# A change to a kernel

A Trainium2 kernel in raw Bass. Each change is traced through the code before it is run; then its result is given, and at the end why.

## The inputs

The reference program's inputs, by name, type and shape:

~~~text
x: float32 [32, 64, 128]
ctx_1024: float32 [32, 1601, 128]
L0_xattn_qkv_w: float32 [384, 128]
L0_xattn_qkv_b: float32 [384]
L0_xattn_sa_out_w: float32 [128, 128]
L0_xattn_sa_out_b: float32 [128]
L0_xattn_in_proj_w: float32 [384, 128]
L0_xattn_in_proj_b: float32 [384]
L0_xattn_mha_out_w: float32 [128, 128]
L0_xattn_mha_out_b: float32 [128]
L0_xattn_lin1_w: float32 [512, 128]
L0_xattn_lin1_b: float32 [512]
L0_xattn_lin2_w: float32 [128, 512]
L0_xattn_lin2_b: float32 [128]
L0_xattn_ln1_g: float32 [128]
L0_xattn_ln1_b: float32 [128]
L0_xattn_ln2_g: float32 [128]
L0_xattn_ln2_b: float32 [128]
L0_xattn_ln3_g: float32 [128]
L0_xattn_ln3_b: float32 [128]
L0_attn_wq: float32 [128, 128]
L0_attn_w_down: float32 [128, 64]
L0_attn_wk_up: float32 [64, 128]
L0_attn_wv_up: float32 [64, 128]
L0_attn_wo: float32 [128, 128]
L0_ffn_gate_weight: float32 [32, 128]
L0_ffn_e_score_correction_bias: float32 [32]
L0_ffn_experts_gate_up: float32 [32, 128, 128]
L0_ffn_experts_down: float32 [32, 128, 64]
L0_ffn_shared_gate_w: float32 [128, 128]
L0_ffn_shared_up_w: float32 [128, 128]
L0_ffn_shared_down_w: float32 [128, 128]
L1_xattn_W_Q: float32 [128, 128]
L1_xattn_b_Q: float32 [128]
L1_xattn_W_K: float32 [128, 128]
L1_xattn_b_K: float32 [128]
L1_xattn_W_V: float32 [128, 128]
L1_xattn_b_V: float32 [128]
L1_xattn_W_O: float32 [128, 128]
L1_xattn_b_O: float32 [128]
L1_attn_Wq: float32 [128, 128]
L1_attn_bq: float32 [128]
L1_attn_Wk: float32 [128, 128]
L1_attn_bk: float32 [128]
L1_attn_Wv: float32 [128, 128]
L1_attn_bv: float32 [128]
L1_attn_Wo: float32 [128, 128]
L1_attn_bo: float32 [128]
L1_attn_Ws1: float32 [128, 64]
L1_attn_bs1: float32 [64]
L1_attn_Ws2: float32 [64, 1]
L1_attn_bs2: float32 [1]
L1_ffn_W_in: float32 [2040, 128]
L1_ffn_b_in: float32 [2040]
L1_ffn_W_out: float32 [128, 2040]
~~~

## The kernel

This version passes the check below. Parts that the changes do not touch are left out, as marked.

~~~python
from contextlib import ExitStack
import numpy as np
import concourse.bass as bass
from concourse import mybir
ALU = mybir.AluOpType
ACT = mybir.ActivationFunctionType
AX = mybir.AxisListType
F32 = mybir.dt.float32
BF16 = mybir.dt.bfloat16
B, S, D, NK = 32, 64, 128, 1601
N = B * S
CH = 512
NC = N // CH
# ... lines 14 to 33 left out
class Attention:
# ... lines 35 to 75 left out
    def number_jobs(self):
# ... lines 77 to 87 left out
        for b, kind, n in ((0, "K", 4), (0, "V", 4), (1, "K", 4), (0, "M", len(self.mjobs)), (0, "R", 1)):
# ... lines 89 to 97 left out
    def emptied_by(self, job):
        return {"K": ["act", "dve"], "V": ["act"], "M": ["dve"], "R": ["act", "dve"] if self.halved else ["act"]}[job[1]]
    def banks(self, job):
        first = 8 - self.work_banks
        return sorted(first + at % self.work_banks for at in self.job_at[job])
# ... lines 103 to 109 left out
AHEAD = {"M": 1, "R": 1, "V": 1, "K": 2}
# ... lines 111 to 134 left out
B_COLS = _o
# ... lines 136 to 139 left out
def kernel_body(nc, xT, ctxT, wpack, bpack, experts, picks, trees, outT):
    ctx = ExitStack()
    with ctx:
# ... lines 143 to 149 left out
        ps = ctx.enter_context(nc.psum_tensor("ps", [128, 8, 512], F32))
        W = sb("W", [128, W_COLS], F32)
        WB = sb("WB", [128, B_COLS], BF16)
# ... lines 153 to 163 left out
        KSA = KST[:, :, :, :].rearrange("p a g k -> p (a g k)")[:, 0:4 * N].rearrange("p (g n) -> p g n", g=4)
# ... lines 165 to 176 left out
        DEC = sb("DEC", [128, 2, CH], BF16)
# ... lines 178 to 181 left out
        def wb(name, rows=128):
            o, n = B_AT[name]
            return WB[0:rows, o:o + n]
# ... lines 185 to 187 left out
        def ck(t, c):
            return t[:, c * CH:(c + 1) * CH]
# ... lines 190 to 203 left out
        def layernorm(role, eng, call, src, dst, ready, gain=None, shift=None, banks_ready=None):
# ... lines 205 to 245 left out
            if role == "pe":
                pe_centre(0)
                pe_centre(1)
                if banks_ready is not None:
                    eng.wait_ge(*banks_ready)
                pe_variance(0)
                pe_centre(2)
                pe_variance(1)
                pe_centre(3)
                pe_variance(2)
                pe_spread(0)
                pe_variance(3)
                for c in range(1, NC):
                    pe_spread(c)
            if role == "act":
                nc.scalar.activation(WARM[:, :], epst[:, :], ACT.Sqrt)
                act_square(0)
                act_square(1)
                act_deviation(0)
                act_square(2)
                act_deviation(1)
                act_square(3)
                act_deviation(2)
                act_deviation(3)
                if gain is not None:
                    for c in range(NC):
                        act_shift(c)
            if role == "dve":
                dve_centred(0)
                dve_centred(1)
                dve_reciprocal(0)
                dve_centred(2)
                dve_reciprocal(1)
                dve_centred(3)
                dve_reciprocal(2)
                dve_scale(0)
                dve_reciprocal(3)
                for c in range(1, NC):
                    dve_scale(c)
            return out_s, n + 1
        def split_rows(role, eng, call, done, stacked, kind, by_act):
            stacked_s = sem(f"stacked_{kind}")
            if role in ("sp", "act"):
                eng.wait_ge(done[0], done[1] + NC - 1)
                for g in by_act if role == "act" else [g for g in range(4) if g not in by_act]:
                    for p, part in enumerate((0, 0, 1)):
                        eng.dma_start(stacked[32 * p:32 * p + 32, g, :],
                                      HLQ[32 * g:32 * g + 32, part, :]).then_inc(stacked_s, 16)
            return stacked_s, (call + 1) * 12 * 16
        def split_halves(role, eng, call, done, stacked, kind, by_act=()):
            stacked_s = sem(f"halves_{kind}")
            parts, order = (HLQ, (0, 0, 1)) if kind == "q" else (HL, (0, 1, 0))
            if role == "sp" or role == "act" and by_act:
                eng.wait_ge(done[0], done[1] + NC - 1)
                for g in by_act if role == "act" else [g for g in range(4) if g not in by_act]:
                    for h in range(2):
                        row, c0 = 64 * h, 32 * g + 16 * h
                        if kind == "q":
                            pair = parts[c0:c0 + 16, 0:1, :].broadcast_to([16, 2, N])
                        else:
                            pair = parts[c0:c0 + 16, :, :]
                        eng.dma_start(stacked[row:row + 32, g, :], pair).then_inc(stacked_s, 16)
                        eng.dma_start(stacked[row + 34:row + 50, g, :], parts[c0:c0 + 16, order[2], :]).then_inc(stacked_s, 16)
            return stacked_s, (call + 1) * 16 * 16
        def project_split(role, eng, call, weights, bname, ready, parts, bank=lo_bank):
            pe_s, hi_s, lo_s = sem("proj_sum"), sem("proj_hi"), sem("proj_lo")
            n = call * NC
            for c in range(NC):
                if role == "pe":
                    eng.wait_ge(ready[0], ready[1] + c)
                    nc.tensor.matmul(bank(c), weights, ck(T, c), start=True, stop=True).then_inc(pe_s, 1)
                if role == "act":
                    eng.wait_ge(pe_s, n + c + 1)
                    nc.scalar.activation(ck(parts[:, 0, :], c), bank(c), ACT.Identity,
                                         bias=bias(bname)).then_inc(hi_s, 1)
                if role == "dve":
                    eng.wait_ge(hi_s, n + c + 1)
# ... lines 323 to 328 stand in the diff
        def cross_attention(role, eng, att, part, bname, inputs_ready=None, banks_ready=None):
            t, NE = att.name, att.NE
            Oall = (ABO[:, N:N + B * att.NO] if att.H == 8 else ABO[:, 0:B * att.NO]).rearrange("p (b o) -> p b o", b=B)
            s_ctx = [sem(f"cross_ctx{i}") for i in range(3)]
            s_kst = [sem(f"{t}_kst{i}") for i in range(3)]
            freed = {"act": sem("cross_freed_act"), "dve": sem("cross_freed_dve")}
            filled = sem(f"{t}_filled")
            mx, negm, qbuilt = (sem(f"cross_{k}") for k in ("mx", "negm", "qbuilt"))
            scores, exps, pv, oev = (sem(f"cross_{k}") for k in ("scores", "exps", "pv", "oev"))
            ready, vones, bv_rows, bv_cols, bv_out = (sem(f"cross_{k}") for k in ("ready", "vones", "bvr", "bvc", "bvo"))
            past = 1 if att is XA1 else 0
            items = B * past
            units = B * XA0.NE * past
            spare = T if past else A
            SUM = att.sum_bank
            half = [slice(64 * h, 64 * h + HALF) for h in range(2)]
            def heads(x):
                return x.rearrange("p (h e) -> p h e", e=att.d + 1)[:, :, 0:att.d]
            def keys(b):
                return C[:, :].bitcast(BF16).rearrange("p (a n) -> p a n", a=2) if b % 2 else HL
            def context(b):
                return CT[:, b % 3, :] if b % 3 < 2 else spare[:, 0:NK]
            def context_in(b):
                return s_ctx[b % 3], 16 * (len(range(b % 3, B, 3)) * past + b // 3 + 1)
            def kst_landed(b):
                return s_kst[b % 3], (b // 3 + 1) * att.stacks * 16
            def work(job):
                banks = att.banks(job)
                return ps[:, banks[0], :] if len(banks) == 1 else ps[:, banks[0]:banks[1] + 1:banks[1] - banks[0], :]
            def banks_free(job):
                for by, count in att.emptied_before(job).items():
                    eng.wait_ge(freed[by], XA0.total[by] * past + count)
            def emptied(job, by):
                return freed[by], XA0.total[by] * past + att.freed[job][by]
            def filled_with(job):
                return filled, att.filled[job]
            def unit(b, x):
                return b * NE + x
            def score_banks(b, x):
                first, last = sorted((2 * unit(b, x) + i) % att.score_banks for i in range(2))
                return ps[:, first:last + 1:last - first, :]
            def buffer(b, x):
                return unit(b, x) % 4
            def pe_keys(b, j):
                job = (b, "K", j)
                c0, n = att.kchunks[j]
                if j == 0:
                    eng.wait_ge(*context_in(b))
                banks_free(job)
                nc.tensor.matmul(work(job)[:, 0:n], w(f"{t}_k"), context(b)[:, c0:c0 + n],
                                 start=True, stop=True).then_inc(filled, 1)
            def pe_values(b, j):
                job = (b, "V", j)
                banks_free(job)
                for i, tile in enumerate(att.vjobs[j]):
                    k0, n = att.tiles[tile]
                    mm = nc.tensor.matmul(heads_out(work(job)[0:n, i * D:(i + 1) * D]), context(b)[:, k0:k0 + n],
                                          heads(w(f"{t}_v")), start=True, stop=True)
                mm.then_inc(filled, 1)
            def heads_out(x):
                return x.rearrange("p (h e) -> p h e", e=att.d)
            def pe_maxima(b, j):
                job = (b, "M", j)
                g, c0, n = att.mjobs[j]
                if j == 0:
                    eng.wait_ge(qbuilt, items + b + 1)
                    eng.wait_ge(*kst_landed(b))
                banks_free(job)
                if att.halved:
                    for h in range(2):
                        mm = nc.tensor.matmul(work(job)[:, h, 0:n], QW[half[h], b % 3, g * 128:(g + 1) * 128],
                                              KST[half[h], b % 3, g, c0:c0 + n], start=True, stop=True,
                                              tile_position=(64 * h, 0))
                else:
                    mm = nc.tensor.matmul(work(job)[:, 0:n], QW[0:RAW, b % 3, g * 128:(g + 1) * 128],
                                          KST[0:RAW, b % 3, g, c0:c0 + n], start=True, stop=True)
                mm.then_inc(filled, 1)
            def pe_shift_rows(b, j):
                job = (b, "R", j)
# ... lines 408 to 416 left out
            def pe_scores(b, x):
                if x == 0:
                    for by in att.freed[(b, "R", 0)]:
                        eng.wait_ge(*emptied((b, "R", 0), by))
# ... lines 421 to 436 left out
            def pe_product(b, x):
# ... lines 438 to 444 left out
                for ti, tile in enumerate(att.exps[x]):
                    _, n = att.tiles[tile]
# ... lines 447 to 467 left out
            def act_exp(b, x):
                n = att.tiles[att.exps[x][0]][1]
                banks = len(att.exps[x]) * att.W // 512
# ... lines 471 to 473 left out
                nc.scalar.activation(Pb[0:n, buffer(b, x), 0:banks * 512].rearrange("p (a c) -> p a c", a=banks),
                                     score_banks(b, x)[0:n, 0:banks, :], ACT.Exp, scale=att.scale).then_inc(exps, 1)
# ... lines 476 to 497 left out
            def act_shift_rows(b):
                job = (b, "R", 0)
# ... lines 500 to 508 left out
            def dve_maxima(b, j):
# ... lines 510 to 514 left out
                first, last = att.banks(job)[0], att.banks(job)[-1]
# ... lines 516 to 520 left out
                else:
                    nc.vector.reduce_max(MX[:, b % 2, j:j + 1], work(job)[:, 0:n], AX.X).then_inc(freed["dve"], 1)
            def dve_shift(b):
                eng.wait_ge(*emptied((b, "M", len(att.mjobs) - 1), "dve"))
                top = MG[:, b % 2, 0:att.units]
                if att.halved:
                    nc.vector.reduce_max(top.rearrange("p (g h) -> p g h", h=2),
                                         MX[:, b % 2, :].rearrange("p (g c h) -> p g h c", g=4, h=2), AX.X).then_inc(mx, 1)
                else:
                    nc.vector.reduce_max(top, MX[:, b % 2, 0:16].rearrange("p (g c) -> p g c", g=4), AX.X).then_inc(mx, 1)
                eng.wait_ge(mx, 2 * items + 2 * b + 1)
                if b >= 2:
                    eng.wait_ge(*filled_with((b - 2, "R", 0)))
                nc.vector.scalar_tensor_tensor(MH[:, b % 2, 0:att.units, 0], top, -2.0, top, ALU.mult, ALU.add).then_inc(mx, 1)
                eng.wait_ge(mx, 2 * items + 2 * b + 2)
                nc.vector.scalar_tensor_tensor(MH[:, b % 2, 0:att.units, 1], top, -1.0, MH[:, b % 2, 0:att.units, 0],
                                               ALU.mult, ALU.subtract).then_inc(negm, 1)
            def dve_shift_rows(b):
                job = (b, "R", 0)
                eng.wait_ge(*filled_with(job))
                nc.vector.tensor_copy(QW[96:98, b % 3, :], work(job)[96:98, :]).then_inc(freed["dve"], 1)
            def pool_queries(b):
                if b >= 3:
                    eng.wait_ge(scores, units + (b - 2) * NE)
                if b:
                    eng.wait_ge(qbuilt, items + b)
                rows = 64 + HALF if att.halved else RAW
                mask = HM[0:rows, :] if att.halved else wb("hm2", rows=rows)
                nc.gpsimd.tensor_tensor(
                    QW[0:rows, b % 3, :].rearrange("p (g h q) -> p g h q", g=4, h=2),
                    QS[0:rows, :, b * S:(b + 1) * S].unsqueeze(2).broadcast_to([rows, 4, 2, S]),
                    mask.unsqueeze(1).unsqueeze(3).broadcast_to([rows, 4, 2, S]), ALU.mult).then_inc(qbuilt, 1)
            def sp_context(b):
                if b == 2:
                    eng.wait_ge(sem("proj_sum"), NC * (past + 1))
                else:
                    eng.wait_ge(*filled_with((b - 3, "V", len(att.vjobs) - 1)))
                eng.dma_start(context(b), ctxT[b]).then_inc(s_ctx[b % 3], 16)
            def sp_stack(b):
                eng.wait_ge(*emptied((b, "K", 3), "dve"))
                if b >= 3:
                    eng.wait_ge(scores, units + (b - 2) * NE)
                if att.halved:
                    for g in range(4):
                        for h in range(2):
                            a, c0 = 64 * h, 32 * g + 16 * h
                            eng.dma_start(KST[a:a + 32, b % 3, g, :], keys(b)[c0:c0 + 16, :, 0:NK]).then_inc(s_kst[b % 3], 16)
                            eng.dma_start(KST[a + 34:a + 50, b % 3, g, :], keys(b)[c0:c0 + 16, 0, 0:NK]).then_inc(s_kst[b % 3], 16)
                else:
                    for p, term in enumerate((0, 1, 0)):
                        for g in range(4):
                            eng.dma_start(KST[32 * p:32 * p + 32, b % 3, g, :], keys(b)[32 * g:32 * g + 32, term, 0:NK]
                                          ).then_inc(s_kst[b % 3], 16)
            if part == "first":
                for j in range(4):
                    if role == "pe":
                        pe_keys(0, j)
                    if role == "act":
                        act_keys(0, j)
                    if role == "dve":
                        dve_keys_low(0, j)
                if role == "sp":
                    sp_stack(0)
                return emptied((0, "K", 3), "dve")
            if role == "pe":
                eng.wait_ge(sem("ones_set"), 2 + past)
                eng.wait_ge(ready, past + 1)
                pe_value_bias()
                for j in range(4):
                    pe_values(0, j)
                pe_value_bias_out()
                for j in range(4):
                    pe_keys(1, j)
                for j in range(len(att.mjobs)):
                    pe_maxima(0, j)
                pe_shift_rows(0, 0)
                for b in range(B):
# ... lines 598 to 603 stand in the diff
                            pe_product(b - 1, NE + j)
                        if kind == "M" and b + 1 < B:
                            pe_maxima(b + 1, j)
                        if kind == "R" and b + 1 < B:
                            pe_shift_rows(b + 1, j)
                        if kind == "V" and b + 1 < B:
                            pe_values(b + 1, j)
                        if kind == "K" and b + 2 < B:
                            pe_keys(b + 2, j)
                for x in range(NE - att.late, NE):
                    pe_product(B - 1, x)
            if role == "act":
                for j in range(4):
                    act_values(0, j)
                for j in range(4):
                    act_keys(1, j)
                act_shift_rows(0)
                for b in range(B):
                    for kind, j in att.order:
                        if kind == "S":
                            act_exp(b, j)
                        if kind == "P" and j == -1 and b:
                            act_output(b - 1)
                        if kind == "R" and j == 0 and b + 1 < B:
                            act_shift_rows(b + 1)
                        if kind == "V" and b + 1 < B:
                            act_values(b + 1, j)
                        if kind == "K" and b + 2 < B:
                            act_keys(b + 2, j)
                act_output(B - 1)
            if role == "dve":
                eng.wait_ge(*banks_ready)
                nc.vector.memset(ps[:, SUM, :], 0.0).then_inc(ready, 1)
                eng.wait_ge(bv_rows, past + 1)
                nc.vector.tensor_copy(BV[:, 0:2], ps[:, SUM, 0:2]).then_inc(bv_cols, 1)
                eng.wait_ge(bv_out, past + 1)
                nc.vector.tensor_tensor(BV[:, 2:3], ps[:, SUM, 8:9], bias(bname), ALU.add)
                for j in range(4):
                    dve_keys_low(1, j)
                for j in range(len(att.mjobs)):
                    dve_maxima(0, j)
                dve_shift(0)
                if att.halved:
                    dve_shift_rows(0)
                for b in range(B):
                    for kind, j in att.order:
                        if kind == "M" and b + 1 < B:
                            dve_maxima(b + 1, j)
                            if j == len(att.mjobs) - 1:
                                dve_shift(b + 1)
                        if kind == "R" and att.halved and b + 1 < B:
                            dve_shift_rows(b + 1)
                        if kind == "H" and b + 2 < B:
                            dve_keys_low(b + 2, j)
            if role == "pool":
                eng.wait_ge(sem("ones_set"), 2 + past)
                for u in range(2):
                    if u:
                        eng.wait_ge(vones, 2 * past + 1)
                    nc.gpsimd.memset(V[:, u, :, 0:att.NV].rearrange("p t (h e) -> p t h e", h=att.H)[:, :, :, att.d],
                                     1.0).then_inc(vones, 1)
                eng.wait_ge(vones, 2 * past + 2)
                eng.wait_ge(*inputs_ready)
                pool_queries(0)
                pool_queries(1)
                for b in range(B):
                    for kind, j in att.order:
                        if kind == "M" and j == 0 and b + 2 < B:
                            pool_queries(b + 2)
            if role == "sp":
                sp_context(2)
                sp_stack(1)
                sp_context(3)
                for b in range(B):
                    for kind, j in att.order:
                        if kind == "H" and j == 3 and b + 2 < B:
                            sp_stack(b + 2)
                        if kind == "V" and j == 3 and b + 4 < B:
                            sp_context(b + 4)
        def self_attention(role, eng, att, q_stacked, k_stacked, src, banks_ready):
# ... lines 684 to 693 left out
            emptied_by = {"V": {"dve": 1}, "M": {"dve": 1}, "R": {"act": 1, "dve": 1}}
            first = [("V", 0, 0), ("M", 0, 0), ("M", 0, 1), ("M", 1, 0), ("M", 1, 1), ("R", 0, 0), ("R", 0, 1),
                     ("M", 2, 0), ("M", 2, 1), ("R", 1, 0), ("R", 1, 1)]
            later = [job for p in range(pairs) for job in
                     (("V", p + 1, 0), ("M", p + 3, 0), ("M", p + 3, 1), ("R", p + 2, 0), ("R", p + 2, 1))]
            for job in first + later:
                if job[1] < pairs:
                    owner.append(job)
                    filled_at[job] = len(owner)
                    by_job = {"act": 2} if job[0] == "R" and job[2] == 0 else emptied_by[job[0]]
# ... lines 704 to 737 left out
            def pe_shift_rows(p):
                eng.wait_ge(negm, before + p + 1)
                for u in range(2):
                    bank_free(("R", p, u))
                    for g in range(4):
                        for h in range(2):
                            row = 32 + 64 * h
                            mm = nc.tensor.matmul(work(("R", p, u))[row:row + 2, g * 128:(g + 1) * 128],
# ... lines 746 to 748 left out
            def pe_scores(p):
                for u in range(2):
                    for by in emptied_at[("R", p, u)]:
                        eng.wait_ge(*emptied(("R", p, u), by))
                if before + p:
                    eng.wait_ge(exps, before + p)
                for g in range(4):
                    for u in range(2):
                        for h in range(2):
                            mm = nc.tensor.matmul(
                                ps[64 * u:64 * u + 64, h, g * 128:(g + 1) * 128], KSA[half[h], g, tokens(p, u)],
                                queries(p, u)[half[h], g * 128:(g + 1) * 128],
                                start=True, stop=True, skip_group_check=True, tile_position=(64 * h, 64 * u))
                mm.then_inc(scores, 1)
            def pe_product(p):
                eng.wait_ge(*emptied(("V", p, 0), "dve"))
                if p:
                    eng.wait_ge(oev, before + p)
                else:
                    eng.wait_ge(ready, past + 1)
                eng.wait_ge(exps, before + p + 1)
                for r, quad, h0, nh, v0, oc in att.groups:
                    m = nh * (att.d + 1)
                    for u in range(2):
                        mm = nc.tensor.matmul(
                            ps[32 * quad:32 * quad + m, 2 + u, oc:oc + nh * S], V[64 * u:64 * u + 64, p % 2, 0, v0:v0 + m],
                            Pb[64 * u:64 * u + 64, p % 2, att.columns(h0):att.columns(h0) + nh * S],
                            start=(r == 0), stop=True, skip_group_check=True, tile_position=(64 * u, 32 * quad))
                mm.then_inc(pv, 1)
            def act_exp(p):
                if p >= 2:
                    eng.wait_ge(pv, before + p - 1)
                eng.wait_ge(scores, before + p + 1)
                nc.scalar.activation(Pb[:, p % 2, :], ps[:, 0:2, :].rearrange("p a c -> p (a c)"), ACT.Exp, scale=att.scale
                                     ).then_inc(exps, 1)
            def act_shift_rows(p):
                for u in range(2):
                    eng.wait_ge(*filled_with(("R", p, u)))
                    for row in (32, 96) if u == 0 else (32,):
                        nc.scalar.activation(queries(p, u)[row:row + 2, :], work(("R", p, u))[row:row + 2, :], ACT.Copy
                                             ).then_inc(freed["act"], 1)
            def act_output(p):
                eng.wait_ge(pv, before + p + 1)
                nc.scalar.activation(Oall[:, 2 * p:2 * p + 2, :], ps[:, 2:4, 0:att.NO], ACT.Copy).then_inc(oev, 1)
            def dve_values(p):
                eng.wait_ge(*filled_with(("V", p, 0)))
                if p >= 2:
                    eng.wait_ge(pv, before + p - 1)
                nc.vector.tensor_tensor(V[:, p % 2, 0, 0:att.NV], work(("V", p, 0))[:, 0:att.NV], w(f"{att.name}_vb"),
                                        ALU.add).then_inc(freed["dve"], 1)
            def dve_maxima(p):
                if p >= 2:
                    eng.wait_ge(negm, before + p - 1)
                for h in range(2):
                    eng.wait_ge(*filled_with(("M", p, h)))
                    nc.vector.reduce_max(MX[:, p % 2, 8 * h:8 * h + 8],
                                         work(("M", p, h)).rearrange("p (a c) -> p a c", a=att.units), AX.X
                                         ).then_inc(freed["dve"], 1)
            def dve_shift(p):
                for h in range(2):
                    eng.wait_ge(*emptied(("M", p, h), "dve"))
                if p >= 2:
                    eng.wait_ge(*filled_with(("R", p - 2, 1)))
                top = MX[:, p % 2, 0:16]
                nc.vector.scalar_tensor_tensor(MH[:, p % 2, :, 0], top, -2.0, top, ALU.mult, ALU.add).then_inc(mx, 1)
                eng.wait_ge(mx, before + p + 1)
                nc.vector.scalar_tensor_tensor(MH[:, p % 2, :, 1], top, -1.0, MH[:, p % 2, :, 0],
                                               ALU.mult, ALU.subtract).then_inc(negm, 1)
            def dve_shift_rows(p):
                eng.wait_ge(*filled_with(("R", p, 1)))
                nc.vector.tensor_copy(queries(p, 1)[96:98, :], work(("R", p, 1))[96:98, :]).then_inc(freed["dve"], 1)
            def pool_queries(p):
                if p >= 4:
                    eng.wait_ge(scores, before + p - 3)
                for u in range(2):
                    if before + p + u:
                        eng.wait_ge(qbuilt, 2 * before + 2 * p + u)
                    nc.gpsimd.tensor_tensor(
                        queries(p, u)[0:64 + rows, :].rearrange("p (g h q) -> p g h q", g=4, h=2),
                        QS[0:64 + rows, :, tokens(p, u)].unsqueeze(2).broadcast_to([64 + rows, 4, 2, S]),
                        HM[0:64 + rows, :].unsqueeze(1).unsqueeze(3).broadcast_to([64 + rows, 4, 2, S]), ALU.mult
                        ).then_inc(qbuilt, 1)
            if role == "pe":
# ... lines 832 to 837 stand in the diff
                pe_maxima(1)
                pe_shift_rows(0)
                pe_maxima(2)
                pe_shift_rows(1)
                for p in range(pairs):
                    pe_scores(p)
                    if p:
                        pe_product(p - 1)
                    if p + 1 < pairs:
                        pe_values(p + 1)
                    if p + 3 < pairs:
                        pe_maxima(p + 3)
                    if p + 2 < pairs:
                        pe_shift_rows(p + 2)
                pe_product(pairs - 1)
            if role == "act":
                act_shift_rows(0)
                act_shift_rows(1)
                for p in range(pairs):
                    act_exp(p)
                    if p:
                        act_output(p - 1)
                    if p + 2 < pairs:
                        act_shift_rows(p + 2)
                act_output(pairs - 1)
            if role == "dve":
                eng.wait_ge(*banks_ready)
                nc.vector.memset(ps[:, 2:4, :].rearrange("p a c -> p (a c)"), 0.0).then_inc(ready, 1)
                dve_values(0)
                dve_maxima(0)
                dve_shift(0)
                dve_maxima(1)
                dve_shift(1)
                dve_shift_rows(0)
                dve_maxima(2)
                dve_shift(2)
                dve_shift_rows(1)
                for p in range(pairs):
                    if p + 1 < pairs:
                        dve_values(p + 1)
                    if p + 3 < pairs:
                        dve_maxima(p + 3)
                        dve_shift(p + 3)
                    if p + 2 < pairs:
                        dve_shift_rows(p + 2)
            if role == "pool":
                eng.wait_ge(*q_stacked)
                eng.wait_ge(*mask_rows)
                eng.wait_ge(sem("half_mask"), 6 * 16)
                for p in range(pairs):
                    pool_queries(p)
        def attention_out(role, eng, att, call, wname, den, bname, dst, residual):
            t = att.name
            Oall = (ABO[:, N:N + B * att.NO] if att.H == 8 else ABO[:, 0:B * att.NO]).rearrange(
                "p (b o) -> p b o", b=B)
            outputs = (sem("cross_oev"), B * (1 + (att is XA1))) if att.cross else (sem("self_oev"), B // 2 * (1 + (att is SA1)))
            scaled_s, sel_s, den_s, rec_s, own_s, spread_s, on_s, pe_s, out_s = (
                sem(f"ao_{k}") for k in ("scaled", "sel", "den", "rec", "own", "spread", "on", "pe", "out"))
            nb = CH // S
            n = call * NC
            more = sum(att.blocks) - 2
            sel_before = NC * sum(sum(a.blocks) - 2 for a in (XA0, SA0, XA1)[:call])
            ms, quad = W_AT["m_sel"][0], W_AT["quad"][0]
            flat = CT[:, :, :].rearrange("p a n -> p (a n)")
            REC = flat[:, 0:CH]
            def own(c):
                return flat[:, (c + 1) * CH:(c + 2) * CH]
            def sel(r, c):
                return ck(C, c) if r == 0 else Pb[:, c // 2, c % 2 * CH:(c % 2 + 1) * CH]
            def bank(r, c):
                return lo_bank(c) if r == 0 else hi_bank(c)
            def block(r, h, c):
                return Oall[:, nb * c:nb * (c + 1), att.bases[r] + h * S:att.bases[r] + (h + 1) * S]
            def by_item(x):
                return x.rearrange("p (b q) -> p b q", b=nb)
            for c in range(NC):
                if role == "act":
                    if c == 0:
                        eng.wait_ge(*outputs)
                    for r in range(2):
                        nc.scalar.activation(by_item(sel(r, c)), block(r, 0, c), ACT.Copy,
                                             scale=1.0 if att.H == 8 else W[:, ms + 4 * r:ms + 4 * r + 1]
                                             ).then_inc(scaled_s, 1)
                if role == "dve":
                    done = 0
                    for r in range(2):
                        for h in range(1, att.blocks[r]):
                            if h == 1:
                                eng.wait_ge(scaled_s, 2 * (n + c) + r + 1)
                            else:
                                eng.wait_ge(sel_s, sel_before + c * more + done)
                            nc.vector.scalar_tensor_tensor(
                                by_item(sel(r, c)), block(r, h, c), W[:, ms + 4 * r + h:ms + 4 * r + h + 1],
                                by_item(sel(r, c)), ALU.mult, ALU.add).then_inc(sel_s, 1)
                            done += 1
                if role == "pe":
                    eng.wait_ge(scaled_s, 2 * (n + c) + 2)
                    if more:
                        eng.wait_ge(sel_s, sel_before + (c + 1) * more)
                    for r in range(2):
                        mm = nc.tensor.matmul(ps[32 * c:32 * c + 32, 4, :], w(den, r * 32, r * 32 + 32), sel(r, c),
                                              start=(r == 0), stop=(r == 1), tile_position=(0, 32 * c))
                    mm.then_inc(den_s, 1)
            if role == "dve":
                eng.wait_ge(den_s, n + NC)
                nc.vector.reciprocal(REC, ps[:, 4, :]).then_inc(rec_s, 1)
            if role == "act":
                eng.wait_ge(rec_s, call + 1)
# ... lines 946 to 951 stand in the diff
                                     start=True, stop=True).then_inc(spread_s, 1)
            if role == "pe":
                spread_heads(0)
            for c in range(NC):
                if role == "pe":
                    if c + 1 < NC:
                        spread_heads(c + 1)
                    for r in range(2):
                        eng.wait_ge(on_s, 2 * (n + c) + r + 1)
                        mm = nc.tensor.matmul(lo_bank(c), w(wname, r * D, (r + 1) * D), sel(r, c),
                                              start=(r == 0), stop=(r == 1))
                    mm.then_inc(pe_s, 1)
            for c in range(NC + 1):
                if role == "dve" and c < NC:
                    for r in range(2):
                        eng.wait_ge(spread_s, 2 * (n + c) + r + 1)
                        nc.vector.tensor_tensor(sel(r, c), sel(r, c), bank(r, c), ALU.mult).then_inc(on_s, 1)
                if role == "dve" and c > 0:
                    p = c - 1
                    eng.wait_ge(pe_s, n + p + 1)
                    if bname is None:
                        ins = nc.vector.tensor_tensor(ck(dst, p), lo_bank(p), ck(residual, p), ALU.add)
                    else:
                        shift = BV[:, 2:3] if att.cross else bias(bname)
                        ins = nc.vector.scalar_tensor_tensor(ck(dst, p), lo_bank(p), shift, ck(residual, p),
                                                             ALU.add, ALU.add)
                    ins.then_inc(out_s, 1)
            return out_s, n + 1
        def diagonal_attention(role, eng, ready):
            s = {k: sem(f"dg_{k}") for k in ("q", "k", "v", "qev", "prod", "s", "top", "rel", "e", "rec", "vev", "p",
                                             "an", "o", "out")}
            root = float(np.sqrt(np.float32(D)))
            for c in range(NC):
                if role == "pe":
                    eng.wait_ge(ready[0], ready[1] + c)
                    nc.tensor.matmul(lo_bank(c), w("c_q"), ck(T, c), start=True, stop=True).then_inc(s["q"], 1)
                    nc.tensor.matmul(hi_bank(c), w("c_k"), ck(T, c), start=True, stop=True).then_inc(s["k"], 1)
                if role == "act":
                    eng.wait_ge(s["q"], c + 1)
                    nc.scalar.activation(ck(A, c), lo_bank(c), ACT.Identity, bias=bias("c_bq")).then_inc(s["qev"], 1)
                if role == "dve":
                    eng.wait_ge(s["qev"], c + 1)
                    eng.wait_ge(s["k"], c + 1)
                    nc.vector.scalar_tensor_tensor(ck(A, c), hi_bank(c), bias("c_bk"), ck(A, c),
                                                   ALU.add, ALU.mult).then_inc(s["prod"], 1)
            for c in range(NC):
                if role == "pe":
                    eng.wait_ge(s["prod"], c + 1)
                    nc.tensor.matmul(lo_bank(c), w("c_v"), ck(T, c), start=True, stop=True).then_inc(s["v"], 1)
                    for i in range(4):
                        t = 4 * c + i
                        mm = nc.tensor.matmul(hi_bank(c // 2 * 2)[:, t % 8:t % 8 + 1], A[:, t * 128:(t + 1) * 128],
                                              w("ones", 0, 1), start=True, stop=True)
                    if c % 2:
                        mm.then_inc(s["s"], 1)
                if role == "act":
                    eng.wait_ge(s["v"], c + 1)
                    nc.scalar.activation(ck(Bt, c), lo_bank(c), ACT.Identity, bias=bias("c_bv")).then_inc(s["vev"], 1)
            for h in range(2):
                cols = slice(8 * h, 8 * h + 8)
                if role == "dve":
                    eng.wait_ge(s["s"], h + 1)
                    nc.vector.tensor_scalar(DEV[:, cols], hi_bank(2 * h)[:, 0:8], root, None, ALU.mult
                                            ).then_inc(s["top"], 1)
                    eng.wait_ge(s["top"], h + 1)
                    nc.vector.scalar_tensor_tensor(COL[:, cols], hi_bank(2 * h)[:, 0:8], root, DEV[:, cols],
                                                   ALU.mult, ALU.subtract).then_inc(s["rel"], 1)
                if role == "act":
                    eng.wait_ge(s["rel"], h + 1)
                    nc.scalar.activation(COL[:, cols], COL[:, cols], ACT.Exp).then_inc(s["e"], 1)
            for h in range(2):
                cols = slice(8 * h, 8 * h + 8)
                if role == "dve":
                    eng.wait_ge(s["e"], h + 1)
                    nc.vector.reciprocal(DEV[:, cols], COL[:, cols]).then_inc(s["rec"], 1)
                    eng.wait_ge(s["rec"], h + 1)
                    nc.vector.tensor_tensor(COL[:, cols], COL[:, cols], DEV[:, cols], ALU.mult).then_inc(s["p"], 1)
# ... lines 1029 to 1083 left out
        def rotary(role, eng, call, wname, rows, srcT, ready, parts, sums):
# ... lines 1085 to 1087 left out
            nb = CH // S
            for c in range(NC):
                if role == "pe":
# ... lines 1091 to 1093 left out
                    nc.tensor.matmul(lo_bank(c), w(wname, 0, D, rows=rows), srcT[0:rows, c * CH:(c + 1) * CH],
                                     start=True, stop=True)
                    nc.tensor.matmul(hi_bank(c), w(wname, D, 2 * D, rows=rows), srcT[0:rows, c * CH:(c + 1) * CH],
# ... lines 1097 to 1118 left out
        def moe_stage(role, eng, ready):
# ... lines 1120 to 1230 left out
            def down(sweep, item, slot, cc, last=False):
# ... lines 1232 to 1234 left out
                nc.tensor.matmul(ps[:, cc, :], ew(slot, 2), Pb[:, 1, cc * CH:(cc + 1) * CH],
# ... lines 1236 to 1254 left out
            def act_item(sweep, item):
                for cc in range(2):
                    eng.wait_ge(s["gu"], unit(sweep, item, cc) + 1)
                    nc.scalar.activation(Pb[:, 0, cc * CH:(cc + 1) * CH], ps[:, 2 + cc, :], ACT.Silu
                                         ).then_inc(s["gate"], 1)
            def dve_item(sweep, item, shared=False):
                for cc in range(2):
                    h = Pb[:, 1, cc * CH:(cc + 1) * CH]
# ... lines 1263 to 1265 left out
                    ins = nc.vector.tensor_tensor(h, ps[:, 4 + cc, :], Pb[:, 0, cc * CH:(cc + 1) * CH], ALU.mult)
# ... lines 1267 to 1333 left out
        def tree_stage(role, eng, ready):
# ... lines 1335 to 1351 left out
            def paths(sweep, tree, cc):
                eng.wait_ge(s["dec"], unit(sweep, tree, cc) + 1)
                nc.tensor.matmul(ps[0:INNER, 6, :], WB[0:INNER, tree_c:tree_c + INNER], DEC[0:INNER, cc, :],
                                 start=True, stop=True)
                nc.tensor.matmul(ps[:, 7, :], WB[0:INNER, tree_c + INNER:tree_c + NODES], DEC[0:INNER, cc, :],
                                 start=True, stop=True).then_inc(s["path"], 1)
            def down(sweep, tree, slot, cc, first=False, last=False):
# ... lines 1359 to 1361 left out
                nc.tensor.matmul(ps[:, cc, :], tw(slot, 2, rows=INNER), Pb[0:INNER, cc, 0:CH], start=first, stop=False)
                nc.tensor.matmul(ps[:, cc, :], tw(slot, 3), Pb[:, cc, CH:2 * CH], start=False, stop=last
# ... lines 1364 to 1375 left out
            def act_tree(sweep, tree, slot):
                for cc in range(2):
# ... lines 1378 to 1381 left out
                    nc.scalar.activation(Pb[0:INNER, cc, 0:CH], ps[0:INNER, 2 + cc, :], ACT.Silu,
                                         bias=biases(slot, 0, INNER))
                    nc.scalar.activation(Pb[:, cc, CH:2 * CH], ps[:, 4 + cc, :], ACT.Silu, bias=biases(slot, 1, 128)
                                         ).then_inc(s["acts"], 1)
            def dve_tree(sweep, tree, slot):
                for cc in range(2):
# ... lines 1388 to 1392 left out
                    for k, rows, thr in ((0, INNER, "thr0"), (1, 128, "thr1")):
                        h = Pb[0:rows, cc, k * CH:(k + 1) * CH]
# ... lines 1395 to 1432 left out
        def choice_stage(role, eng, ready):
            s = {k: sem(f"ch_{k}") for k in ("h", "relu", "i", "imp", "rows", "chain", "not")}
            if role == "pe":
# ... lines 1436 to 1438 left out
                for c in range(NC):
                    eng.wait_ge(s["relu"], c + 1)
                    nc.tensor.matmul(ps[0:1, 4 + c, :], w("ws2", rows=64), A[0:64, c * CH:(c + 1) * CH],
                                     start=True, stop=True).then_inc(s["i"], 1)
            if role == "act":
                for c in range(NC):
                    eng.wait_ge(s["h"], c + 1)
                    nc.scalar.activation(A[0:64, c * CH:(c + 1) * CH], ps[0:64, c, :], ACT.Relu, bias=bias("bs1", 64)
                                         ).then_inc(s["relu"], 1)
                for c in range(NC):
                    eng.wait_ge(s["i"], c + 1)
                    nc.scalar.activation(Bt[0:1, c * CH:(c + 1) * CH], ps[0:1, 4 + c, :], ACT.Sigmoid, bias=bias("bs2", 1)
# ... lines 1451 to 1470 left out
        def program(role, eng):
            first_w, stream, rest_w = sem("loaded_first"), sem("loaded_stream"), sem("loaded_rest")
            if role == "sp":
# ... lines 1474 to 1477 left out
                eng.dma_start(WB[:, :], bpack).then_inc(rest_w, 16)
# ... lines 1479 to 1491 left out
            s = layernorm(role, eng, 0, X, T, None, banks_ready=keys_out)
# ... lines 1493 to 1503 left out
            if role == "sp":
# ... lines 1505 to 1510 left out
                (hm2, _), (hm4, _) = B_AT["hm2"], B_AT["hm4"]
# ... lines 1512 to 1525 left out
            if role == "act":
                for c in range(NC):
                    eng.wait_ge(lat_pe, c + 1)
                    nc.scalar.activation(C[0:64, c * CH:(c + 1) * CH], lo_bank(c)[0:64, :], ACT.Copy).then_inc(lat, 1)
# ... lines 1530 to 1532 left out
            k_stacked = split_halves(role, eng, 0, k_lo, KSA, "k", (2, 3))
            self_attention(role, eng, SA0, q_stacked, k_stacked, C, (k_lo[0], k_lo[1] + NC - 1))
# ... lines 1535 to 1544 left out
            s = layernorm(role, eng, 6, X, T, s, banks_ready=keys_out)
# ... lines 1546 to 1557 left out
            k_stacked = split_halves(role, eng, 1, k_lo, KSA, "k", (0, 1))
            self_attention(role, eng, SA1, q_stacked, k_stacked, T, (k_lo[0], k_lo[1] + NC - 1))
# ... lines 1560 to 1565 left out
        def _(eng):
            program("pe", eng)
        @block.vector
        def _(eng):
            program("dve", eng)
        @block.scalar
        def _(eng):
            program("act", eng)
        @block.gpsimd
        def _(eng):
            program("pool", eng)
        @block.sync
        def _(eng):
# ... lines 1579 to 1765 left out
~~~

## The check

Each version is built for the chip and then run in the instruction-level simulator with its race detector on. The run must end, and the outputs must be finite and agree with the reference within bounds. A version can fail by a data race, a semaphore race, a deadlock, NaN or inf, wrong values, a read of memory that it has not written, or a refusal by the build. The simulator fills memory that was never written with NaN and refuses most reads of bytes that still belong to an earlier tile.

## Change 1, to the kernel above

~~~diff
--- before.py
+++ after.py
@@ -323,6 +323,9 @@
                     nc.vector.scalar_tensor_tensor(ck(parts[:, 1, :], c), bank(c), bias(bname), ck(parts[:, 0, :], c),
                                                    ALU.add, ALU.subtract).then_inc(lo_s, 1)
             return lo_s, n + 1
+        def keep_busy(bank, n):
+            for _ in range(n):
+                nc.tensor.matmul(ps[:, bank, :], WB[:, 0:128], WB[:, 0:CH], start=True, stop=True)
         def load_context(role, eng, att, item):
             if role == "sp":
                 eng.dma_start(CT[:, item, :], ctxT[item]).then_inc(sem(f"cross_ctx{item}"), 16)
@@ -598,6 +601,8 @@
                     for kind, j in att.order:
                         if kind == "S":
                             pe_scores(b, j)
+                            if b == B - 1:
+                                keep_busy(att.banks((b, "R", 0))[0], 2)
                         if kind == "P" and j >= 0:
                             pe_product(b, j)
                         if kind == "P" and j < 0 and b:
@@ -832,6 +837,9 @@
                 eng.wait_ge(*banks_ready)
                 pe_values(0)
                 eng.wait_ge(sem("ones_set"), 3)
+                for landed in range(k_stacked[1] - 15 * 16, k_stacked[1], 16):
+                    eng.wait_ge(k_stacked[0], landed)
+                    keep_busy(0, 2)
                 eng.wait_ge(*k_stacked)
                 eng.wait_ge(*mask_rows)
                 pe_maxima(0)
@@ -946,6 +954,8 @@
                 for c in range(NC):
                     nc.scalar.activation(own(c), REC, ACT.Copy, scale=W[:, quad + c:quad + c + 1]).then_inc(own_s, 1)
             def spread_heads(c):
+                if c == 0:
+                    keep_busy(7, 8)
                 eng.wait_ge(own_s, n + c + 1)
                 for r in range(2):
                     nc.tensor.matmul(bank(r, c), w(den, 64 + r * D, 64 + (r + 1) * D), own(c),
~~~

### Trace

1. Hunks in order.
 - `keep_busy(bank, n)`: a new helper. It issues n matmuls with `WB[:, 0:128]` stationary and `WB[:, 0:CH]` moving into `ps[:, bank, :]`, and it increments no semaphore.
 - Cross-attention PE: for `b == B - 1`, two such matmuls after each `pe_scores`, into the first bank of job (31,"R",0).
 - Self-attention PE: a loop of 15 waits on `k_stacked[0]`, each followed by two matmuls into bank 0, before the full wait.
 - `spread_heads(0)`: eight matmuls into bank 7 before the `own_s` wait.

2. Are the operands legal? `WB` is `[128, B_COLS]` BF16 in SBUF. The output is 512 fp32 columns, which is one 2 KiB bank, and the Trainium skill gives one bank as the limit for a matmul output. `start=True` means overwriting, and no later sum builds on these values. `WB` is filled by `eng.dma_start(WB[:, :], bpack).then_inc(rest_w, 16)`. The PE wait on `rest_w` and the value of `B_COLS` are left out, so neither is settled here.

3. Self-attention bank 0. Who used it before? `eng.wait_ge(*banks_ready)` has the value `k_lo[1] + NC - 1`, the last low-part pass of DVE in `project_split`. Each low-part pass itself waited on the ACT high-part pass, so both readers of the projection banks are finished. The next user of bank 0 is `pe_scores`, on PE itself, and matmuls complete in program order. The `ready` memset covers banks 2 and 3 only. Bank 0 closes.

4. The waits of that loop. `split_halves` returns `(call + 1) * 16 * 16`, so 256 in the first call. `range(256 - 240, 256, 16)` gives 16, 32, ..., 240: fifteen values. The second call gives 272, ..., 496. All values can be reached, since 4 groups × 2 halves × 2 DMAs is 16 DMAs of 16 each, so there is no deadlock.

5. Which increment meets a given value? With `by_act` = (2, 3), SP issues g = 0, 1 (eight DMAs) and ACT issues g = 2, 3 (eight DMAs). All do `.then_inc(stacked_s, 16)` on one semaphore, `halves_k`, and no wait stands between the DMAs within either role. So all sixteen may be in flight together. At `landed` = 16, the first DMA of SP, the first of ACT or any later one can supply the count. At 128, any eight of sixteen can. At 240, any fifteen can.

6. Does queue order make those waits definite? No. The Trainium skill's DMA page says completion is not FIFO per issuing engine. It also says that two DMAs in flight on one semaphore can fill a count jointly from partial completions of each. Even a single queue would leave value 16 ambiguous, and here there are two.

7. Was the old code open to the same thing? It had `eng.wait_ge(*k_stacked)` at 256, which needs all sixteen increments, so only one set can meet it. `q_stacked` from the same kind of helper and `half_mask` at `6 * 16` are likewise totals. The kernel also splits `s_kst` and `s_ctx` into three semaphores by item, which keeps rounds apart. The new partial waits are of another kind.

8. Does it matter that no data depends on them? `keep_busy` reads `WB`, not `KSA`, and `pe_maxima(0)` still follows the wait for 256. Values are therefore unaffected. The wait itself is nevertheless met by differing increments, which is the check's semaphore race irrespective of data.

9. Cross-attention bank. `pe_scores` at x = 0 waits on `emptied((b, "R", 0), by)` before the filler, so the R readers are done. A V job of item 31 placed later in that same bank would be the danger; `number_jobs` and `att.order` are left out, so this stays open.

10. Bank 7 in `spread_heads(0)`. In self-attention, R is waited for in `pe_scores`, V in `pe_product`, and the maxima through `negm`, whose chain contains `emptied(("M", p, h), "dve")`. All those readers are ahead of the filler in PE's order. The denominators sit in bank 4, which `REC` reads, so bank 7 does not touch them. It closes as far as the lines show.

11. Weighing. The strongest finding is the set of partial waits, 16 to 240, on a semaphore raised by sixteen unordered DMAs from two queues; it holds on every schedule in which the detector examines orderings. The open bank in step 9 is only possible. The forecast is a semaphore race, first at the `halves_k` wait in the first self-attention, with values otherwise correct.

Verdict before the run: it fails with a semaphore race (chance of passing: 13 in 100).

### Result

The version failed with a semaphore race.

~~~text
SemaphoreRace: PE (I-8314) waits for semaphore $176 halves_k >= 16, which can be met by Activation (I-29124) (incremented it to 16) and also by SP (I-33004) (incremented it to 64): on hardware the wait may pass after either.
~~~

## Trying a fix

Step 5 found it: the first partial wait, PE (I-8314) for `halves_k` >= 16, is met by Activation (I-29124), incrementing to 16, or SP (I-33004), to 64. A repair must drop all fifteen partial thresholds and keep the thirty filler matmuls before the complete wait, 256 then 512.

~~~diff
--- before.py
+++ after.py
@@ -838,7 +838,5 @@
                 pe_values(0)
                 eng.wait_ge(sem("ones_set"), 3)
-                for landed in range(k_stacked[1] - 15 * 16, k_stacked[1], 16):
-                    eng.wait_ge(k_stacked[0], landed)
-                    keep_busy(0, 2)
+                keep_busy(0, 30)
                 eng.wait_ge(*k_stacked)
                 eng.wait_ge(*mask_rows)
~~~

PE now waits on `halves_k` only at 256 and 512, which need every DMA of the calls so far, so no choice between increments is left. The thirty matmuls run sooner, but still after `banks_ready` and before `pe_scores`, so bank 0 is free. They are no longer paced by the DMAs. What remains open is the load of `WB`, and the fillers in the cross-attention bank and bank 7, whose faults the first message may have hidden. Chance of passing: 82 in 100.

The patched version passed the check.

The run confirms that the race on `halves_k` is gone and that no second fault shows; the patched version was not run on a chip. The patch cures the fault by removing the ambiguous waits. It keeps thirty fillers per self-attention call but gives up their pacing by the arriving DMAs. Dropping all fifteen thresholds was not the only possible repair, as the try's "must" suggests: a separate semaphore for each DMA would make each wait definite and keep the pacing. That bank 0 is free at that point rests partly on left-out lines. No run tested the bank 7 or cross-attention hunks alone.

## Why change 1 failed

The message names two unordered increments that can each meet the wait. The rule is that, where a wait for at least a count still needs DMA increments, an increment which it leaves out must be ordered after the wait, or after the increments that the wait counts; it races only when it is ordered after neither. Before the change, `eng.wait_ge(*k_stacked)` protected these lines, since its total needs all sixteen increments of the call.

On a chip the partial waits guard no data: `keep_busy` reads `WB`, and `eng.wait_ge(*k_stacked)` still precedes `pe_maxima(0)`. The DMA page says an intermediate count does not tell which bytes have landed, but nothing here relies on that. Only the filler's timing could vary, so only the checker objects.

The trace in hindsight. The forecast was right. Steps 5 and 6 decided it: sixteen DMAs issued from two queues, and no FIFO completion. Recounted, step 4 holds: fifteen waits, 16 to 240 in the first call and 272 to 496 in the second. Step 3 is unsupported where it makes `banks_ready` a pass of `project_split`. The lines that set `k_lo` are left out. `rotary` also takes `parts` and writes `lo_bank` and `hi_bank`, and the wait in `sp_context` for `NC * (past + 1)` on `proj_sum` fits one `project_split` call per cross-attention. Step 3's closing of bank 0 rests on that reading.

Step 2 left the load of `WB` open, and step 9 left open a V job of item 31 sharing the filler's bank, since `number_jobs` and `att.order` are left out. The patched version keeps the cross-attention filler of step 9 and passed with it; a pass settles nothing about the chip. Step 10 traced bank 7 for self-attention only, although `attention_out` also serves `att.cross`; that filler too remains in the patched version.

To carry over. When a change adds waits for partial counts on a semaphore, list every DMA that increments it and the queue that issues it. A partial count that still needs DMA increments is definite only where each increment that it leaves out is ordered after the wait or after the increments that it counts. Here the sixteen DMAs of a call are in flight unordered, so only the total that includes all sixteen is definite, even though the gated work reads none of their data.
